# A change to a kernel

A Trainium2 kernel in raw Bass. Each change is traced through the code before it is run; then its result is given, and at the end why.

## The inputs

From the reference program:

~~~python
kernel_name = 'mk_adj_resnorm_d2_adj_r2_8d173a'
~~~

The reference program's inputs, by name, type and shape:

~~~text
x: float32 [64, 128, 256]
adj: int32 [128, 128]
L0_gnn_W_heads: float32 [4, 256, 256]
L0_gnn_a_heads: float32 [4, 512]
L0_gnn_W_out: float32 [1024, 256]
L0_gnn_a_out: float32 [512]
L0_gnn_w1: float32 [256, 256]
L0_gnn_b1: float32 [256]
L0_gnn_w2: float32 [256, 256]
L0_gnn_b2: float32 [256]
L0_gnn_ln_gamma: float32 [256]
L0_gnn_ln_beta: float32 [256]
L1_gnn_Wq: float32 [256, 256]
L1_gnn_bq: float32 [256]
L1_gnn_Wk: float32 [256, 256]
L1_gnn_bk: float32 [256]
L1_gnn_Wv: float32 [256, 256]
L1_gnn_bv: float32 [256]
L1_gnn_Wo: float32 [256, 256]
L1_gnn_bo: float32 [256]
~~~

## The kernel

This version passes the check below. Parts that the changes do not touch are left out, as marked.

~~~python
from contextlib import ExitStack
import concourse.bass as bass
from concourse import mybir
F32 = mybir.dt.float32
F32R = mybir.dt.float32r
BF16 = mybir.dt.bfloat16
I32 = mybir.dt.int32
ALU = mybir.AluOpType
ACT = mybir.ActivationFunctionType
AX = mybir.AxisListType.X
P = 128
F = 256
KC = F // P
G = 2
HA = 4
O1 = HA * F
K1 = O1 // P
HM = 8
DH = F // HM
RT = P // DH
OB = HM // RT
MASKED = -1e11
SLOPE = 0.01
EPS = 1e-5
# ... lines 25 to 39 stand in the diff
class Count:
    def __init__(self, base, step=0, turn=None):
        self.base, self.step, self.turn = base, step, turn
    def plus(self, n):
        return Count(self.base + n, self.step, self.turn)
    def times(self, n):
        return Count(self.base * n, self.step * n, self.turn)
    def half(self):
        return Count(self.base // 2, self.step // 2, self.turn)
    def value(self):
        return self.base if self.turn is None else self.turn * self.step + self.base
def build(nc, x, xT, adj, W_heads, a_heads, W_out, a_out, w1, b1, w2, b2, ln_gamma, ln_beta,
          WqT, bq, WkT, bk, WvT, bv, WoT, bo, eye, pick, pick2, out):
    NB = x.shape[0]
    NG = NB // G
    FULL = LAGS["E"] + 2
# ... lines 56 to 59 left out
    with ExitStack() as ctx:
        def sb(name, shape, dt=F32):
            return ctx.enter_context(nc.sbuf_tensor(name, shape, dt))
# ... lines 63 to 65 left out
        wf_w = parts("wf_w", [P, KC, P])
        wo_w = parts("wo_w", [P, K1, F + 2])
        w1_w = parts("w1_w", [P, KC, F])
        w2_w = parts("w2_w", [P, KC, F])
        wq_w = parts("wq_w", [P, KC, F])
        wk_w = parts("wk_w", [P, KC, F])
# ... lines 72 to 74 left out
        ident_r = sb("ident_r", [P, P], F32R)
# ... lines 76 to 81 left out
        colsum = sb("colsum", [P, F + 2])
# ... lines 83 to 88 left out
        bq_c = sb("bq_c", [P, OB])
        bk_c = sb("bk_c", [P, OB])
# ... lines 91 to 93 left out
        x_t = parts("x_t", [P, KC, G, P])
        f_t = sb("f_t", [LOW + 2 * HA, G, P], F32R)
        add_p = sb("add_p", [P, HA, G, P])
        add_max = sb("add_max", [P, HA * G])
# ... lines 98 to 103 left out
        gat_gp = parts("gat_gp", [P, G, K1, P])
        wh2 = sb("wh2", [P, G, F + 2])
        f2 = sb("f2", [P, G, 4])
        f2_t = sb("f2_t", [4, G, P], F32R)
# ... lines 108 to 114 left out
        gat2_g = shared[:, 512:1024].rearrange("p (k b n) -> p k b n", k=KC, b=G)
        y2 = shared[:, 1024:2048].rearrange("p (a b n) -> p a b n", a=2, b=G)
        gat2_gp = parts("gat2_gp", [P, KC, G, P])
        hid = sb("hid", [P, KC, G, P])
        hid_p = parts("hid_p", [P, KC, G, P])
        y = sb("y", [P, G, F])
        stats = sb("stats", [P, G, 6])
        mv = sb("mv", [P, G, 2])
# ... lines 123 to 132 left out
        x1_t = parts("x1_t", [P, KC, G, P])
        q_s = sb("q_s", [P, OB, G, P])
        k_s = sb("k_s", [P, OB, G, P])
        v_s = sb("v_s", [P, G, HM, DH + 1])
        qk_p = sb("qk_p", [P, RT, OB, G, P])
        qk_max = sb("qk_max", [P, RT, OB * G])
# ... lines 139 to 141 left out
        mha_t = parts("mha_t", [P, KC, G, P])
        stats2 = sb("stats2", [P, G, 6])
        mv2 = sb("mv2", [P, 2, G, 2])
        vare2 = sb("vare2", [P, G])
        rstd2 = sb("rstd2", [P, G])
        out_s = sb("out_s", [P, 2, G, F])
# ... lines 148 to 163 left out
        bank = {"d0": ctx.enter_context(nc.psum_tensor("d0", [P, 1024], F32)),
                "d1": ctx.enter_context(nc.psum_tensor("d1", [P, 1024], F32))}
        for name in ("b4", "b5", "b6", "b7"):
            bank[name] = ctx.enter_context(nc.psum_tensor(name, [P, 512], F32))
        def at(product):
            return bank[PLACE[product]]
# ... lines 170 to 174 left out
        pe_done = sems("ffn1_done f_t_done qk_scores_done_0 qk_scores_done_1 ffn2_done add_scores_done_0 "
                    "add_scores_done_1 wh2_done_0 wh2_done_1 wh_done_0 wh_done_1 f2_t_done add2_scores_done "
                    "p2_t_done qk_probs_t_done_0 qk_probs_t_done_1 p_t_done_0 p_t_done_1 x1_t_done gat2_done "
                    "mha_done_0 mha_done_1 gat_done_0 gat_done_1 q_done k_done mha_t_done v_done proj_done")
        act_done = sems("x_t_high hid_ready f_t_high qk_exp_0 qk_exp_1 add_exp wh_ready_0 wh_ready_1 add2_exp "
                     "p2_t_ready qk_pt_ready_0 qk_pt_ready_1 p_t_ready_0 p_t_ready_1 x1_t_high gat2_exp gat2_high "
                     "slope_0 slope_1 slope2 gat_exp_0 gat_exp_1 q_ready k_ready mha_t_high")
        dve_done = sems("x_t_low hid_high hid_low f_t_low qk_max_0 qk_max_1 qk_sub_0 qk_sub_1 y_ready y_stats y_mv "
                     "leaky_0 leaky_1 add_max_ready add_sub y_scaled y_added y1_stats y1_mv wh2_ready_0 wh2_ready_1 "
                     "f2_high f2_low add_sum_ready add_rec_ready add_norm x1_ready f2_t_ready leaky2 "
                     "add2_max_ready add2_sub add2_sum_ready add2_rec_ready add2_norm x1_t_low gat2_ready "
                     "gat2_low mha_rec_0 mha_rec_1 mha_ready_0 mha_ready_1 gat_ready_0 gat_ready_1 gat_high_0 "
                     "gat_high_1 mha_t_low v_ready y2_ready y2_stats y2_mv out_ready")
        pool_done = sems("xb_ready vare_ready rstd_ready vare1_ready rstd1_ready vare2_ready rstd2_ready x1b_ready "
# ... lines 189 to 191 left out
        stored = [ctx.enter_context(nc.semaphore(f"stored_{i}")) for i in range(2)]
# ... lines 193 to 200 left out
        def flat(t, names):
            return t.rearrange(f"p {names} -> p ({names})")
# ... lines 203 to 216 left out
        def _(sp):
# ... lines 218 to 228 left out
            def body(g, live, it):
                if "A" in live:
                    par = g["A"].base % 2
                    if g["A"].base >= 2:
                        sp.wait_ge(dve_done["x_t_low"], g["A"].plus(-1).value())
                    sp.dma_start(x_in[:, par], xT[:, g["A"].value()]).then_inc(x_landed[par], 16)
                if "B" in live:
                    par = g["B"].base % 2
                    if g["B"].base >= 2:
                        sp.wait_ge(pool_done["xb_ready"], g["B"].plus(-1).value())
                    sp.dma_start(x_res[:, par], x_groups[:, g["B"].value()]).then_inc(xres_landed[par], 16)
                if "E" in live:
                    par = g["E"].base % 2
                    sp.wait_ge(dve_done["out_ready"], g["E"].plus(1).value())
                    sp.dma_start(out_groups[:, g["E"].value()], out_s[:, par]).then_inc(stored[par], 16)
            iterations(sp, body)
            for par in range(2):
                sp.wait_ge(stored[par], 16 * (NG // 2))
        @block.tensor
        def _(pe):
            def read(product, it):
                ring = [p for p in PRODUCTS if p[1] == PLACE[product]]
                here = [p[0] for p in ring].index(product)
                for back in range(1, 8 * len(ring)):
                    _, _, stage, last_read = ring[(here - back) % len(ring)]
                    before = it.plus((here - back) // len(ring) - LAGS[stage])
                    if it.turn is not None or 0 <= before.base < NG:
                        return by_name[last_read], before.plus(1).value()
                return weights_ready, 2
            pe.wait_ge(big_landed, 16 * 5)
            pe.wait_ge(set_pool, 5)
            pe.wait_ge(set_dve, 2 * K1)
            for k in range(K1):
                mm = pe.matmul(bank["b4"][:, 0:F + 2], ones[:], stage_wo[:, k, :], start=(k == 0), stop=(k == K1 - 1))
            mm.then_inc(set_pe, 1)
            pe.wait_ge(small_landed, 16 * (len(small_w) + 12))
            for fc in range(KC):
                for oc in range(KC):
                    mm = pe.matmul(bank["b5"][:, fc:fc + 1], small_stage(0)[:, oc, fc * P:(fc + 1) * P],
                                   ones[:, 0:1], start=(oc == 0), stop=(oc == KC - 1))
            mm.then_inc(set_pe, 1)
            pe.wait_ge(weights_ready, 2)
            def split_product(dst, lhs, rhs):
                n = len(lhs[0])
                for k in range(n):
                    for i, (a, b) in enumerate(((0, 0), (0, 1), (1, 0))):
                        mm = pe.matmul(dst, lhs[a][k], rhs[b][k], start=(k == 0 and i == 0),
                                       stop=(k == n - 1 and i == 2))
                return mm
            def chunks(pair, index):
                return [[index(t, k) for k in range(KC)] for t in pair]
# ... lines 280 to 303 stand in the diff
                    pe.wait_ge(*read("qk_scores_0", it))
                    pe.wait_ge(*read("qk_scores_1", it))
                    halves = [at("qk_scores_0"), at("qk_scores_1")]
                    tiles = [halves[r // 2][:, (r % 2) * 512:(r % 2 + 1) * 512] for r in range(RT)]
                    for r in range(RT):
                        pe.matmul(tiles[r], ident_b[:], mask4[:].rearrange("p a n -> p (a n)"), start=True, stop=True)
                    for ob in range(OB):
                        for b in range(G):
                            j = ob * G + b
                            for r in range(RT):
                                rows = slice(r * DH, (r + 1) * DH)
                                mm = pe.matmul(tiles[r][:, j * P:(j + 1) * P], q_s[rows, ob, b, :], k_s[rows, ob, b, :],
                                               start=False, stop=True, skip_group_check=True)
                                if j == OB * G - 1 and r == 1:
# ... lines 318 to 335 stand in the diff
                        pe.wait_ge(*read(f"add_scores_{hp}", it))
                        ps = at(f"add_scores_{hp}")
                        by_graph = ps[:].rearrange("p (h b m) -> p b h m", h=2, b=G)
                        pe.matmul(ps[:], ident_b[:], mask4[:].rearrange("p a n -> p (a n)"), start=True, stop=True)
                        for b in range(G):
                            pe.matmul(by_graph[:, b], f_t[:, b, :], pick_r[:, 2 * hp:2 * hp + 2, :],
                                      start=False, stop=False, skip_group_check=True)
                        for h in range(2):
                            mm = pe.matmul(ps[:, h * G * P:(h + 1) * G * P], pick_r[:, HA + 2 * hp + h, :],
# ... lines 345 to 359 stand in the diff
                    for half in range(2):
                        cols = slice(half * 512, (half + 1) * 512)
                        mm = split_product(ps[:, cols], chunks(x_t, lambda t, k: t[:, k, b, :]),
                                           chunks(wh_w, lambda t, k: t[:, k, cols]))
                    mm.then_inc(pe_done[f"wh_done_{b}"], 1)
                if A:
                    wh_product(0)
                if A:
                    wh_product(1)
                if C:
                    for half in range(2):
                        pe.wait_ge(*read(f"qk_probs_t_{half}", it))
                        ps = at(f"qk_probs_t_{half}")
                        pe.wait_ge(act_done[f"qk_exp_{half}"], n_c)
                        for r in range(2):
                            for j in range(OB * G):
                                c = (r * OB * G + j) * P
                                mm = pe.transpose(ps[:, c:c + P], qk_p[:, 2 * half + r, j // G, j % G, :], ident[:])
                        mm.then_inc(pe_done[f"qk_probs_t_done_{half}"], 1)
                if A:
                    pe.wait_ge(dve_done["add_norm"], n_a)
                    for hp in range(HA // 2):
                        pe.wait_ge(*read(f"p_t_{hp}", it))
# ... lines 383 to 387 left out
                        mm.then_inc(pe_done[f"p_t_done_{hp}"], 1)
                if B:
                    pe.wait_ge(*read("f2_t", it))
                    ps = at("f2_t")
                    pe.wait_ge(dve_done["f2_low"], n_b)
# ... lines 393 to 395 left out
                if D:
                    pe.wait_ge(*read("x1_t", it))
                    ps = at("x1_t")
                    pe.wait_ge(dve_done["x1_ready"], n_d)
# ... lines 400 to 404 left out
                if B:
                    pe.wait_ge(*read("add2_scores", it))
                    ps = at("add2_scores")
                    pe.wait_ge(dve_done["f2_t_ready"], n_b)
                    pe.matmul(ps[:, 0:G * P], ident_b[:], mask4[:, 0:G, :].rearrange("p a n -> p (a n)"),
                              start=True, stop=True)
                    for b in range(G):
                        pe.matmul(ps[:, b * P:(b + 1) * P], f2_t[:, b, :], pick2_r[:, 0, :], start=False, stop=False,
                                  skip_group_check=True)
                    pe.matmul(ps[:, 0:G * P], pick2_r[:, 1, :], f2_t[:].rearrange("p b n -> p (b n)"),
                              start=False, stop=True, skip_group_check=True).then_inc(pe_done["add2_scores_done"], 1)
                if C:
                    pe.wait_ge(act_done["qk_pt_ready_1"], n_c)
                    pe.wait_ge(dve_done["v_ready"], n_c)
                    for b in range(G):
                        pe.wait_ge(*read(f"mha_{b}", it))
                        ps = at(f"mha_{b}")
                        for h in range(HM):
# ... lines 423 to 439 stand in the diff
                    pe.wait_ge(dve_done["mha_ready_1"], n_c)
                    for kc in range(KC):
                        for b in range(G):
# ... lines 443 to 448 stand in the diff
                    pe.wait_ge(dve_done["add2_norm"], n_b)
                    for b in range(G):
                        mm = pe.transpose(ps[:, b * P:(b + 1) * P], add2_p[:, b, :], ident[:])
                    mm.then_inc(pe_done["p2_t_done"], 1)
                if D:
                    pe.wait_ge(*read("v", it))
                    ps = at("v")
                    for b in range(G):
                        mm = split_product(ps[:, b * F:(b + 1) * F], chunks(x1_t, lambda t, k: t[:, k, b, :]),
                                           chunks(wv_w, lambda t, k: t[:, k, :]))
                    mm.then_inc(pe_done["v_done"], 1)
                if C:
                    pe.wait_ge(*read("proj", it))
                    ps = at("proj")
                    pe.wait_ge(act_done["mha_t_high"], n_c)
                    pe.wait_ge(dve_done["mha_t_low"], n_c)
# ... lines 465 to 468 left out
                if B:
                    pe.wait_ge(*read("gat2", it))
                    ps = at("gat2")
                    pe.wait_ge(act_done["p2_t_ready"], n_b)
# ... lines 473 to 478 left out
                if A:
                    pe.wait_ge(act_done["p_t_ready_1"], n_a)
                    pe.wait_ge(act_done["wh_ready_1"], n_a)
                    for b in range(G):
                        pe.wait_ge(*read(f"gat_{b}", it))
# ... lines 484 to 490 left out
        def _(act):
            for dst, src in ((gamma_r, ln_gamma), (beta_r, ln_beta), (b2_r, b2), (bv_r, bv), (bo_r, bo)):
                act.dma_start(dst[:], src.rearrange("(a o) -> a o", a=1).broadcast_to([P, F])).then_inc(small_landed, 16)
            for dst, src in ((b1_c, b1), (bq_c, bq), (bk_c, bk)):
                act.dma_start(dst[:], src).then_inc(small_landed, 16)
# ... lines 496 to 509 left out
            def body(g, live, it):
                A, B, D, C = ("A" in live), ("B" in live), ("D" in live), ("C" in live)
                n_a, n_b, n_d, n_c = [g[stage].plus(1).value() for stage in "ABDC"]
                if A:
                    par = g["A"].base % 2
# ... lines 515 to 517 left out
                if D:
# ... lines 519 to 522 left out
                    a.then_inc(act_done["hid_ready"], 1)
                if A:
                    act.wait_ge(pe_done["f_t_done"], n_a)
                    act.activation(f_t[:].rearrange("p b n -> p (b n)"), at("f_t")[0:LOW + 2 * HA, 0:G * P], ACT.Copy)\
                        .then_inc(act_done["f_t_high"], 1)
                if C:
                    for half in range(2):
                        act.wait_ge(dve_done[f"qk_sub_{half}"], n_c)
                        t = qk_p[:, 2 * half:2 * half + 2].rearrange("p r o b m -> p (r o b m)")
                        act.activation(t, t, ACT.Exp, scale=float(DH) ** -0.5).then_inc(act_done[f"qk_exp_{half}"], 1)
                if A:
                    for hp in range(HA // 2):
                        act.wait_ge(pe_done[f"add_scores_done_{hp}"], n_a)
                        act.activation(flat(add_p[:, 2 * hp:2 * hp + 2], "h b m"), at(f"add_scores_{hp}")[:], ACT.Copy,
                                       scale=SLOPE).then_inc(act_done[f"slope_{hp}"], 1)
                if A:
                    act.wait_ge(dve_done["add_sub"], n_a)
                    t = add_p[:].rearrange("p h b m -> p (h b m)")
                    act.activation(t, t, ACT.Exp).then_inc(act_done["add_exp"], 1)
                def wh_copy(b):
                    act.wait_ge(pe_done[f"wh_done_{b}"], n_a)
# ... lines 544 to 548 left out
                if C:
                    for half in range(2):
                        act.wait_ge(pe_done[f"qk_probs_t_done_{half}"], n_c)
                        act.activation(qk_pt[:, 2 * half:2 * half + 2].rearrange("p r o b m -> p (r o b m)"),
                                       at(f"qk_probs_t_{half}")[:], ACT.Copy)\
                            .then_inc(act_done[f"qk_pt_ready_{half}"], 1)
                if A:
                    for hp in range(2):
                        act.wait_ge(pe_done[f"p_t_done_{hp}"], n_a)
                        act.activation(add_pt[:, 2 * hp:2 * hp + 2].rearrange("p h b m -> p (h b m)"),
                                       at(f"p_t_{hp}")[:], ACT.Copy)\
                            .then_inc(act_done[f"p_t_ready_{hp}"], 1)
                if D:
                    act.wait_ge(pe_done["x1_t_done"], n_d)
                    act.activation(x1_t[0][:].rearrange("p k b n -> p (k b n)"), at("x1_t")[:], ACT.Copy)\
                        .then_inc(act_done["x1_t_high"], 1)
                if B:
                    act.wait_ge(pe_done["add2_scores_done"], n_b)
                    act.activation(flat(add2_p[:], "b m"), at("add2_scores")[:, 0:G * P], ACT.Copy, scale=SLOPE)\
                        .then_inc(act_done["slope2"], 1)
# ... lines 569 to 586 stand in the diff
                        .then_inc(act_done["p2_t_ready"], 1)
                if B:
                    act.wait_ge(pe_done["gat2_done"], n_b)
                    act.activation(gat2_e.rearrange("p k b n -> p (k b n)"), at("gat2")[:], ACT.Exp,
                                   bias=-1.0).then_inc(act_done["gat2_exp"], 1)
                if B:
                    act.wait_ge(dve_done["gat2_ready"], n_b)
                    act.activation(gat2_gp[0][:], gat2_g, ACT.Copy).then_inc(act_done["gat2_high"], 1)
                if A:
                    act.wait_ge(pe_done["gat_done_0"], n_a)
                    act.activation(gat_e[:, 0, :], at("gat_0")[:], ACT.Exp, bias=-1.0).then_inc(act_done["gat_exp_0"], 1)
                if A:
                    act.wait_ge(pe_done["gat_done_1"], n_a)
                    act.activation(gat_e[:, 1, :], at("gat_1")[:], ACT.Exp, bias=-1.0).then_inc(act_done["gat_exp_1"], 1)
            iterations(act, body)
        @block.gpsimd
        def _(pool):
# ... lines 604 to 619 left out
            def body(g, live, it):
                A, D, C, E = ("A" in live), ("D" in live), ("C" in live), ("E" in live)
                n_a, n_d, n_c, n_e = [g[stage].plus(1).value() for stage in "ADCE"]
# ... lines 623 to 625 left out
                if D:
                    par = g["D"].base % 2
                    pool.wait_ge(xres_landed[par], g["D"].half().plus(1).times(16).value())
                    for b in range(G):
                        p = pool.tensor_tensor(xb[:, b], x_res[:, par, b], beta_r[:], ALU.add)
                    p.then_inc(pool_done["xb_ready"], 1)
# ... lines 632 to 646 left out
        def _(dve):
            done = [0]
# ... lines 649 to 654 left out
            def dot(dst, u, v):
                place = done[0] % 8
                if done[0] >= 8:
                    dve.wait_ge(set_dve, done[0] - 7)
# ... lines 659 to 670 left out
            dve.wait_ge(set_dve, done[0])
            dve.tensor_copy(stage_f[:, :, 0:2 * HA], wa[:])
            dve.tensor_copy(stage_f[:, :, LOW:LOW + 2 * HA], wa[:]).then_inc(score_vectors, 1)
# ... lines 674 to 682 left out
            dve.tensor_scalar(colsum[:, 0:F], bank["b4"][:, 0:F], -1.0, None, ALU.add)
            dve.tensor_copy(colsum[:, F:F + 2], bank["b4"][:, F:F + 2])
            dve.wait_ge(set_pe, 2)
            then(dve.tensor_tensor(b1_c[:], b1_c[:], bank["b5"][:, 0:KC], ALU.subtract))
            dve.tensor_scalar(b2_r[:], b2_r[:], -1.0, None, ALU.add)
            dve.memset(add2_max[:], 0.0).then_inc(weights_ready, 1)
            def row_stats(src, stats, ready):
                for b in range(G):
                    d = dve.bn_stats(stats[:, b], src[:, b])
                d.then_inc(ready, 1)
            def mean_variance(mv, stats, ready):
                for b in range(G):
                    d = dve.bn_aggr(mv[:, b], stats[:, b])
                d.then_inc(ready, 1)
            def body(g, live, it):
                A, B, D, C, E = ("A" in live), ("B" in live), ("D" in live), ("C" in live), ("E" in live)
                n_a, n_b, n_d, n_c, n_e = [g[stage].plus(1).value() for stage in "ABDCE"]
                if E:
                    dve.wait_ge(dve_done["y2_stats"], n_e)
                if A:
                    dve.wait_ge(act_done["x_t_high"], n_a)
                    dve.tensor_tensor(flat(x_t[1][:], "k b n"), x_in[:, g["A"].base % 2], flat(x_t[0][:], "k b n").bitcast(F32),
# ... lines 705 to 710 stand in the diff
                    dve.wait_ge(dve_done["hid_high"], n_d)
                    dve.tensor_tensor(flat(hid_p[1][:], "k b n"), flat(hid[:], "k b n"),
                                      flat(hid_p[0][:], "k b n").bitcast(F32), ALU.subtract).then_inc(dve_done["hid_low"], 1)
                if A:
                    dve.wait_ge(act_done["f_t_high"], n_a)
                    low = flat(f_t[LOW:LOW + 2 * HA], "b n")
# ... lines 717 to 740 stand in the diff
                                      b2_r[:].unsqueeze(1).broadcast_to([P, G, F]), ALU.add).then_inc(dve_done["y_ready"], 1)
                    dve.wait_ge(dve_done["y_ready"], n_d)
# ... lines 743 to 770 stand in the diff
                        d = dve.scalar_tensor_tensor(out=y[:, b], in0=y[:, b], scalar=mv[:, b, 0:1], in1=gamma_r[:],
                                                     op0=ALU.subtract, op1=ALU.mult)
                    d.then_inc(dve_done["y_scaled"], 1)
                    dve.wait_ge(dve_done["y_scaled"], n_d)
                    for b in range(G):
                        d = dve.scalar_tensor_tensor(out=y[:, b], in0=y[:, b], scalar=rstd[:, b:b + 1], in1=xb[:, b],
                                                     op0=ALU.mult, op1=ALU.add)
                    d.then_inc(dve_done["y_added"], 1)
                    dve.wait_ge(dve_done["y_added"], n_d)
                    row_stats(y, stats1, dve_done["y1_stats"])
                    dve.wait_ge(dve_done["y1_stats"], n_d)
                if A:
                    dve.wait_ge(act_done["add_exp"], n_a)
                    p3 = add_p[:].rearrange("p h b m -> p (h b) m")
                    dve.tensor_reduce(add_sum[:], p3, AX, ALU.add).then_inc(dve_done["add_sum_ready"], 1)
                if D:
                    mean_variance(mv1, stats1, dve_done["y1_mv"])
                if A:
                    dve.wait_ge(dve_done["add_sum_ready"], n_a)
                    dve.reciprocal(add_rec[:], add_sum[:]).then_inc(dve_done["add_rec_ready"], 1)
                    dve.wait_ge(dve_done["add_rec_ready"], n_a)
                    dve.tensor_tensor(p3, p3, add_rec[:].unsqueeze(2).broadcast_to([P, HA * G, P]), ALU.mult)\
                        .then_inc(dve_done["add_norm"], 1)
                if B:
                    wh2_values(1)
                    dve.wait_ge(dve_done["wh2_ready_1"], n_b)
                    dve.tensor_copy(f2[:, :, 0:2].bitcast(F32R), wh2[:, :, F:F + 2]).then_inc(dve_done["f2_high"], 1)
                    dve.wait_ge(dve_done["f2_high"], n_b)
                    dve.tensor_tensor(f2[:, :, 2:4], wh2[:, :, F:F + 2], f2[:, :, 0:2], ALU.subtract)\
                        .then_inc(dve_done["f2_low"], 1)
                if D:
                    dve.wait_ge(pool_done["rstd1_ready"], n_d)
# ... lines 803 to 806 left out
                if B:
                    dve.wait_ge(pe_done["f2_t_done"], n_b)
                    dve.tensor_copy(flat(f2_t[:], "b n"), at("f2_t")[0:4, 0:G * P]).then_inc(dve_done["f2_t_ready"], 1)
                if D:
                    dve.wait_ge(act_done["x1_t_high"], n_d)
                    dve.tensor_tensor(flat(x1_t[1][:], "k b n"), at("x1_t")[:], flat(x1_t[0][:], "k b n").bitcast(F32),
                                      ALU.subtract).then_inc(dve_done["x1_t_low"], 1)
                if B:
                    dve.wait_ge(act_done["slope2"], n_b)
                    p2 = flat(add2_p[:], "b m")
                    dve.tensor_tensor(p2, at("add2_scores")[:, 0:G * P], p2, ALU.max).then_inc(dve_done["leaky2"], 1)
                    dve.wait_ge(dve_done["leaky2"], n_b)
                    dve.tensor_reduce(add2_max[:], add2_p[:], AX, ALU.max).then_inc(dve_done["add2_max_ready"], 1)
                    dve.wait_ge(dve_done["add2_max_ready"], n_b)
                    dve.tensor_tensor(add2_p[:], add2_p[:], add2_max[:].unsqueeze(2).broadcast_to([P, G, P]),
                                      ALU.subtract).then_inc(dve_done["add2_sub"], 1)
                    dve.wait_ge(act_done["add2_exp"], n_b)
                    dve.tensor_reduce(add2_sum[:], add2_p[:], AX, ALU.add).then_inc(dve_done["add2_sum_ready"], 1)
                    dve.wait_ge(dve_done["add2_sum_ready"], n_b)
                    dve.reciprocal(add2_rec[:], add2_sum[:]).then_inc(dve_done["add2_rec_ready"], 1)
                    dve.wait_ge(dve_done["add2_rec_ready"], n_b)
                    dve.tensor_tensor(add2_p[:], add2_p[:], add2_rec[:].unsqueeze(2).broadcast_to([P, G, P]),
                                      ALU.mult).then_inc(dve_done["add2_norm"], 1)
                if C:
                    for b in range(G):
                        dve.wait_ge(pe_done[f"mha_done_{b}"], n_c)
                        o3 = at(f"mha_{b}")[:, 0:HM * (DH + 1)].rearrange("p (h d) -> p h d", h=HM)
                        dve.reciprocal(mha_rec[:, b], o3[:, :, DH]).then_inc(dve_done[f"mha_rec_{b}"], 1)
                        dve.wait_ge(dve_done[f"mha_rec_{b}"], n_c)
# ... lines 836 to 838 left out
                if C:
                    dve.wait_ge(act_done["mha_t_high"], n_c)
                    dve.tensor_tensor(flat(mha_t[1][:], "k b n"), at("mha_t")[:], flat(mha_t[0][:], "k b n").bitcast(F32),
                                      ALU.subtract).then_inc(dve_done["mha_t_low"], 1)
                if D:
                    dve.wait_ge(pe_done["v_done"], n_d)
                    dve.tensor_tensor(v_s[:, :, :, 0:DH], at("v")[:].rearrange("p (b h d) -> p b h d", b=G, h=HM),
                                      bv_r[:].rearrange("p (h d) -> p h d", h=HM).unsqueeze(1)
                                      .broadcast_to([P, G, HM, DH]), ALU.add).then_inc(dve_done["v_ready"], 1)
                if C:
                    par = g["C"].base % 2
                    dve.wait_ge(pe_done["proj_done"], n_c)
                    dve.wait_ge(pool_done["x1b_ready"], n_c)
                    dve.tensor_tensor(y2[:, par], at("proj")[:].rearrange("p (b n) -> p b n", b=G), x1b[:, par],
                                      ALU.add).then_inc(dve_done["y2_ready"], 1)
                    dve.wait_ge(dve_done["y2_ready"], n_c)
                    row_stats(y2[:, par], stats2, dve_done["y2_stats"])
                if B:
# ... lines 857 to 862 stand in the diff
                                             op0=ALU.min, op1=ALU.max).then_inc(dve_done[f"gat_ready_{b}"], 1)
                    dve.wait_ge(dve_done[f"gat_ready_{b}"], n_a)
                    dve.tensor_copy(flat(gat_gp[0][:, b], "k n"), gat_g[:, b])\
# ... lines 866 to 876 stand in the diff
           L0_gnn_b2, L0_gnn_ln_gamma, L0_gnn_ln_beta, L1_gnn_Wq, L1_gnn_bq, L1_gnn_Wk, L1_gnn_bk, L1_gnn_Wv,
           L1_gnn_bv, L1_gnn_Wo, L1_gnn_bo):
    import numpy as np
    import concourse.bacc as bacc
    from concourse.bass_utils import run_bass_kernel_spmd
    pick = np.zeros((LOW + 2 * HA, 2 * HA, P), np.float32)
    for c in range(2 * HA):
        pick[[c, LOW + c], c] = 1.0
    pick2 = np.zeros((4, 2, P), np.float32)
    for c in range(2):
        pick2[[c, 2 + c], c] = 1.0
    def columns(v):
        return np.asarray(v).reshape(-1, P).T
    x_t = np.asarray(x).reshape(-1, G, P, KC, P).transpose(4, 0, 3, 1, 2).reshape(P, -1, KC * G * P)
    arrays = {
        "x": x, "xT": x_t, "adj": adj, "W_heads": L0_gnn_W_heads, "a_heads": L0_gnn_a_heads, "W_out": L0_gnn_W_out,
# ... lines 893 to 907 left out
~~~

## The check

Each version is built for the chip and then run in the instruction-level simulator with its race detector on. The run must end, and the outputs must be finite and agree with the reference within bounds. A version can fail by a data race, a semaphore race, a deadlock, NaN or inf, wrong values, a read of memory that it has not written, or a refusal by the build. The simulator fills memory that was never written with NaN and refuses most reads of bytes that still belong to an earlier tile.

## Change 1, to the kernel above

~~~diff
--- before.py
+++ after.py
@@ -25,15 +25,15 @@
 LAGS = {"A": 0, "B": 1, "D": 2, "C": 3, "E": 4}
 LOW = 32
 PRODUCTS = [
-    ("ffn1", "b5", "D", "hid_ready"), ("f_t", "b6", "A", "f_t_low"), ("qk_scores_0", "d0", "C", "qk_sub_0"),
-    ("qk_scores_1", "d1", "C", "qk_sub_1"), ("ffn2", "b7", "D", "y_ready"), ("add_scores_0", "b4", "A", "leaky_0"),
-    ("add_scores_1", "b5", "A", "leaky_1"), ("wh2_0", "b6", "B", "wh2_ready_0"), ("wh2_1", "b7", "B", "wh2_ready_1"),
+    ("qk_scores_0", "d0", "C", "qk_sub_0"), ("qk_scores_1", "d1", "C", "qk_sub_1"), ("ffn1", "b5", "D", "hid_ready"),
+    ("f_t", "b4", "A", "f_t_low"), ("wh2_0", "b6", "B", "wh2_ready_0"), ("add_scores_0", "b4", "A", "leaky_0"),
+    ("add_scores_1", "b5", "A", "leaky_1"), ("ffn2", "b7", "D", "y_ready"), ("wh2_1", "b6", "B", "wh2_ready_1"),
     ("wh_0", "d0", "A", "wh_ready_0"), ("wh_1", "d1", "A", "wh_ready_1"), ("qk_probs_t_0", "d0", "C", "qk_pt_ready_0"),
-    ("qk_probs_t_1", "d1", "C", "qk_pt_ready_1"), ("p_t_0", "b5", "A", "p_t_ready_0"),
-    ("p_t_1", "b6", "A", "p_t_ready_1"), ("f2_t", "b7", "B", "f2_t_ready"), ("x1_t", "b4", "D", "x1_t_low"),
-    ("add2_scores", "b7", "B", "leaky2"), ("mha_0", "b5", "C", "mha_ready_0"), ("mha_1", "b6", "C", "mha_ready_1"),
-    ("q", "b4", "D", "q_ready"), ("k", "b7", "D", "k_ready"), ("mha_t", "b5", "C", "mha_t_low"),
-    ("p2_t", "b4", "B", "p2_t_ready"), ("v", "b6", "D", "v_ready"), ("proj", "b5", "C", "y2_ready"),
+    ("qk_probs_t_1", "d1", "C", "qk_pt_ready_1"), ("p_t_0", "b4", "A", "p_t_ready_0"),
+    ("p_t_1", "b5", "A", "p_t_ready_1"), ("f2_t", "b7", "B", "f2_t_ready"), ("x1_t", "b6", "D", "x1_t_low"),
+    ("add2_scores", "b7", "B", "leaky2"), ("mha_0", "b4", "C", "mha_ready_0"), ("mha_1", "b5", "C", "mha_ready_1"),
+    ("q", "b6", "D", "q_ready"), ("mha_t", "b4", "C", "mha_t_low"), ("k", "b7", "D", "k_ready"),
+    ("p2_t", "b5", "B", "p2_t_ready"), ("v", "b6", "D", "v_ready"), ("proj", "b4", "C", "y2_ready"),
     ("gat2", "b7", "B", "gat2_ready"), ("gat_0", "d0", "A", "gat_ready_0"), ("gat_1", "d1", "A", "gat_ready_1"),
 ]
 PLACE = {product: place for product, place, _, _ in PRODUCTS}
@@ -280,24 +280,6 @@
             def body(g, live, it):
                 A, B, D, C = ("A" in live), ("B" in live), ("D" in live), ("C" in live)
                 n_a, n_b, n_d, n_c = [g[stage].plus(1).value() for stage in "ABDC"]
-                if D:
-                    pe.wait_ge(*read("ffn1", it))
-                    ps = at("ffn1")
-                    pe.wait_ge(act_done["gat2_high"], n_d)
-                    pe.wait_ge(dve_done["gat2_low"], n_d)
-                    for fc in range(KC):
-                        mm = split_product(ps[:, fc * F:(fc + 1) * F],
-                                           chunks(w1_w, lambda t, k: t[:, k, fc * P:(fc + 1) * P]),
-                                           chunks(gat2_gp, lambda t, k: t[:, k].rearrange("p b n -> p (b n)")))
-                    mm.then_inc(pe_done["ffn1_done"], 1)
-                if A:
-                    pe.wait_ge(*read("f_t", it))
-                    ps = at("f_t")
-                    pe.wait_ge(act_done["x_t_high"], n_a)
-                    pe.wait_ge(dve_done["x_t_low"], n_a)
-                    mm = split_product(ps[:, 0:G * P], chunks(wf_w, lambda t, k: t[:, k, :]),
-                                       chunks(x_t, lambda t, k: t[:, k].rearrange("p b n -> p (b n)")))
-                    mm.then_inc(pe_done["f_t_done"], 1)
                 if C:
                     pe.wait_ge(act_done["q_ready"], n_c)
                     pe.wait_ge(act_done["k_ready"], n_c)
@@ -318,18 +300,33 @@
                                     mm.then_inc(pe_done["qk_scores_done_0"], 1)
                     mm.then_inc(pe_done["qk_scores_done_1"], 1)
                 if D:
-                    pe.wait_ge(*read("ffn2", it))
-                    ps = at("ffn2")
-                    pe.wait_ge(dve_done["hid_low"], n_d)
-                    for b in range(G):
-                        split_product(ps[:, b * F:(b + 1) * F], chunks(hid_p, lambda t, k: t[:, k, b, :]),
-                                      chunks(w2_w, lambda t, k: t[:, k, :]))
-                        for oc in range(KC):
-                            for part in gat2_gp:
-                                mm = pe.matmul(ps[:, b * F + oc * P:b * F + (oc + 1) * P], part[:, oc, b, :], ident_r[:],
-                                               start=False, stop=(part is gat2_gp[1]),
-                                               skip_group_check=True)
-                    mm.then_inc(pe_done["ffn2_done"], 1)
+                    pe.wait_ge(*read("ffn1", it))
+                    ps = at("ffn1")
+                    pe.wait_ge(act_done["gat2_high"], n_d)
+                    pe.wait_ge(dve_done["gat2_low"], n_d)
+                    for fc in range(KC):
+                        mm = split_product(ps[:, fc * F:(fc + 1) * F],
+                                           chunks(w1_w, lambda t, k: t[:, k, fc * P:(fc + 1) * P]),
+                                           chunks(gat2_gp, lambda t, k: t[:, k].rearrange("p b n -> p (b n)")))
+                    mm.then_inc(pe_done["ffn1_done"], 1)
+                if A:
+                    pe.wait_ge(*read("f_t", it))
+                    ps = at("f_t")
+                    pe.wait_ge(act_done["x_t_high"], n_a)
+                    pe.wait_ge(dve_done["x_t_low"], n_a)
+                    mm = split_product(ps[:, 0:G * P], chunks(wf_w, lambda t, k: t[:, k, :]),
+                                       chunks(x_t, lambda t, k: t[:, k].rearrange("p b n -> p (b n)")))
+                    mm.then_inc(pe_done["f_t_done"], 1)
+                def wh2_product(b):
+                    pe.wait_ge(*read(f"wh2_{b}", it))
+                    ps = at(f"wh2_{b}")
+                    pe.wait_ge(dve_done[f"gat_high_{b}"], n_b)
+                    pe.wait_ge(pool_done[f"gat_low_{b}"], n_b)
+                    mm = split_product(ps[:, 0:F + 2], [[t[:, b, k, :] for k in range(K1)] for t in gat_gp],
+                                       [[t[:, k, :] for k in range(K1)] for t in wo_w])
+                    mm.then_inc(pe_done[f"wh2_done_{b}"], 1)
+                if B:
+                    wh2_product(0)
                 if A:
                     pe.wait_ge(dve_done["f_t_low"], n_a)
                     for hp in range(HA // 2):
@@ -345,15 +342,21 @@
                                            f_t[:].rearrange("p b n -> p (b n)"), start=False, stop=True,
                                            skip_group_check=True)
                         mm.then_inc(pe_done[f"add_scores_done_{hp}"], 1)
-                if B:
-                    for b in range(G):
-                        pe.wait_ge(*read(f"wh2_{b}", it))
-                        ps = at(f"wh2_{b}")
-                        pe.wait_ge(dve_done[f"gat_high_{b}"], n_b)
-                        pe.wait_ge(pool_done[f"gat_low_{b}"], n_b)
-                        mm = split_product(ps[:, 0:F + 2], [[t[:, b, k, :] for k in range(K1)] for t in gat_gp],
-                                           [[t[:, k, :] for k in range(K1)] for t in wo_w])
-                        mm.then_inc(pe_done[f"wh2_done_{b}"], 1)
+                if D:
+                    pe.wait_ge(*read("ffn2", it))
+                    ps = at("ffn2")
+                    pe.wait_ge(dve_done["hid_low"], n_d)
+                    for b in range(G):
+                        split_product(ps[:, b * F:(b + 1) * F], chunks(hid_p, lambda t, k: t[:, k, b, :]),
+                                      chunks(w2_w, lambda t, k: t[:, k, :]))
+                        for oc in range(KC):
+                            for part in gat2_gp:
+                                mm = pe.matmul(ps[:, b * F + oc * P:b * F + (oc + 1) * P], part[:, oc, b, :], ident_r[:],
+                                               start=False, stop=(part is gat2_gp[1]),
+                                               skip_group_check=True)
+                    mm.then_inc(pe_done["ffn2_done"], 1)
+                if B:
+                    wh2_product(1)
                 def wh_product(b):
                     pe.wait_ge(*read(f"wh_{b}", it))
                     ps = at(f"wh_{b}")
@@ -423,17 +426,18 @@
                             mm = pe.matmul(ps[:, h * (DH + 1):(h + 1) * (DH + 1)], qk_pt[:, h % RT, h // RT, b, :],
                                            v_s[:, b, h, :], start=True, stop=True)
                         mm.then_inc(pe_done[f"mha_done_{b}"], 1)
-                if D:
+                def qk_product(name, w):
                     pe.wait_ge(act_done["x1_t_high"], n_d)
                     pe.wait_ge(dve_done["x1_t_low"], n_d)
-                    for name, w, done in (("q", wq_w, pe_done["q_done"]), ("k", wk_w, pe_done["k_done"])):
-                        pe.wait_ge(*read(name, it))
-                        ps = at(name)
-                        for ob in range(OB):
-                            mm = split_product(ps[:, ob * F:(ob + 1) * F],
-                                               chunks(w, lambda t, k: t[:, k, ob * P:(ob + 1) * P]),
-                                               chunks(x1_t, lambda t, k: t[:, k].rearrange("p b n -> p (b n)")))
-                        mm.then_inc(done, 1)
+                    pe.wait_ge(*read(name, it))
+                    ps = at(name)
+                    for ob in range(OB):
+                        mm = split_product(ps[:, ob * F:(ob + 1) * F],
+                                           chunks(w, lambda t, k: t[:, k, ob * P:(ob + 1) * P]),
+                                           chunks(x1_t, lambda t, k: t[:, k].rearrange("p b n -> p (b n)")))
+                    mm.then_inc(pe_done[f"{name}_done"], 1)
+                if D:
+                    qk_product("q", wq_w)
                 if C:
                     pe.wait_ge(*read("mha_t", it))
                     ps = at("mha_t")
@@ -443,6 +447,8 @@
                             c = (kc * G + b) * P
                             mm = pe.transpose(ps[:, c:c + P], mha[:, b, kc * P:(kc + 1) * P], ident[:])
                     mm.then_inc(pe_done["mha_t_done"], 1)
+                if D:
+                    qk_product("k", wk_w)
                 if B:
                     pe.wait_ge(*read("p2_t", it))
                     ps = at("p2_t")
@@ -569,18 +575,20 @@
                     act.wait_ge(dve_done["add2_sub"], n_b)
                     t = add2_p[:].rearrange("p b m -> p (b m)")
                     act.activation(t, t, ACT.Exp).then_inc(act_done["add2_exp"], 1)
-                if D:
-                    for name, dst, bias, done, ready in (("q", q_s, bq_c, pe_done["q_done"], act_done["q_ready"]),
-                                                         ("k", k_s, bk_c, pe_done["k_done"], act_done["k_ready"])):
-                        act.wait_ge(done, n_d)
-                        for ob in range(OB):
-                            a = act.activation(dst[:, ob].rearrange("p b n -> p (b n)"), at(name)[:, ob * F:(ob + 1) * F],
-                                               ACT.Identity, bias=bias[:, ob:ob + 1])
-                        a.then_inc(ready, 1)
+                def add_bias(name, dst, bias):
+                    act.wait_ge(pe_done[f"{name}_done"], n_d)
+                    for ob in range(OB):
+                        a = act.activation(dst[:, ob].rearrange("p b n -> p (b n)"), at(name)[:, ob * F:(ob + 1) * F],
+                                           ACT.Identity, bias=bias[:, ob:ob + 1])
+                    a.then_inc(act_done[f"{name}_ready"], 1)
+                if D:
+                    add_bias("q", q_s, bq_c)
                 if C:
                     act.wait_ge(pe_done["mha_t_done"], n_c)
                     act.activation(mha_t[0][:].rearrange("p k b n -> p (k b n)"), at("mha_t")[:], ACT.Copy)\
                         .then_inc(act_done["mha_t_high"], 1)
+                if D:
+                    add_bias("k", k_s, bk_c)
                 if B:
                     act.wait_ge(pe_done["p2_t_done"], n_b)
                     act.activation(add2_pt[:].rearrange("p b n -> p (b n)"), at("p2_t")[:, 0:G * P], ACT.Copy)\
@@ -705,6 +713,17 @@
                                       ALU.subtract).then_inc(dve_done["x_t_low"], 1)
                 if E:
                     mean_variance(mv2[:, g["E"].base % 2], stats2, dve_done["y2_mv"])
+                def qk_less_max(half):
+                    dve.wait_ge(pe_done[f"qk_scores_done_{half}"], n_c)
+                    s3 = at(f"qk_scores_{half}")[:].rearrange("p (j m) -> p j m", m=P)
+                    mx = flat(qk_max[:, 2 * half:2 * half + 2], "r j")
+                    dve.tensor_reduce(mx, s3, AX, ALU.max).then_inc(dve_done[f"qk_max_{half}"], 1)
+                    dve.wait_ge(dve_done[f"qk_max_{half}"], n_c)
+                    dve.tensor_tensor(qk_p[:, 2 * half:2 * half + 2].rearrange("p r o b m -> p (r o b) m"), s3,
+                                      mx.unsqueeze(2).broadcast_to([P, 2 * OB * G, P]), ALU.subtract)\
+                        .then_inc(dve_done[f"qk_sub_{half}"], 1)
+                if C:
+                    qk_less_max(0)
                 if D:
                     dve.wait_ge(act_done["hid_ready"], n_d)
                     dve.tensor_copy(hid_p[0][:], hid[:]).then_inc(dve_done["hid_high"], 1)
@@ -717,24 +736,25 @@
                     dve.tensor_tensor(low, at("f_t")[LOW:LOW + 2 * HA, 0:G * P], low.bitcast(F32), ALU.subtract)\
                         .then_inc(dve_done["f_t_low"], 1)
                 if C:
-                    for half in range(2):
-                        dve.wait_ge(pe_done[f"qk_scores_done_{half}"], n_c)
-                        s3 = at(f"qk_scores_{half}")[:].rearrange("p (j m) -> p j m", m=P)
-                        mx = flat(qk_max[:, 2 * half:2 * half + 2], "r j")
-                        dve.tensor_reduce(mx, s3, AX, ALU.max).then_inc(dve_done[f"qk_max_{half}"], 1)
-                        dve.wait_ge(dve_done[f"qk_max_{half}"], n_c)
-                        dve.tensor_tensor(qk_p[:, 2 * half:2 * half + 2].rearrange("p r o b m -> p (r o b) m"), s3,
-                                          mx.unsqueeze(2).broadcast_to([P, 2 * OB * G, P]), ALU.subtract)\
-                            .then_inc(dve_done[f"qk_sub_{half}"], 1)
-                if E:
-                    par = g["E"].base % 2
-                    dve.wait_ge(pool_done["rstd2_ready"], n_e)
-                    if g["E"].base >= 2:
-                        dve.wait_ge(stored[par], g["E"].half().times(16).value())
-                    for b in range(G):
-                        d = dve.tensor_scalar(out_s[:, par, b], y2[:, par, b], mv2[:, par, b, 0:1], rstd2[:, b:b + 1],
-                                              ALU.subtract, ALU.mult)
-                    d.then_inc(dve_done["out_ready"], 1)
+                    qk_less_max(1)
+                if A:
+                    for hp in range(HA // 2):
+                        dve.wait_ge(act_done[f"slope_{hp}"], n_a)
+                        p2 = flat(add_p[:, 2 * hp:2 * hp + 2], "h b m")
+                        dve.tensor_tensor(p2, at(f"add_scores_{hp}")[:], p2, ALU.max)\
+                            .then_inc(dve_done[f"leaky_{hp}"], 1)
+                elif D:
+                    mean_variance(mv, stats, dve_done["y_mv"])
+                if A:
+                    dve.wait_ge(dve_done["leaky_1"], n_a)
+                    p3 = add_p[:].rearrange("p h b m -> p (h b) m")
+                    dve.tensor_reduce(add_max[:], p3, AX, ALU.max).then_inc(dve_done["add_max_ready"], 1)
+                def wh2_values(b):
+                    dve.wait_ge(pe_done[f"wh2_done_{b}"], n_b)
+                    dve.tensor_tensor(wh2[:, b], at(f"wh2_{b}")[:, 0:F + 2], colsum[:], ALU.subtract)\
+                        .then_inc(dve_done[f"wh2_ready_{b}"], 1)
+                if B:
+                    wh2_values(0)
                 if D:
                     dve.wait_ge(pe_done["ffn2_done"], n_d)
                     dve.tensor_tensor(y[:], at("ffn2")[:].rearrange("p (b n) -> p b n", b=G),
@@ -743,28 +763,21 @@
                     row_stats(y, stats, dve_done["y_stats"])
                     dve.wait_ge(dve_done["y_stats"], n_d)
                 if A:
-                    for hp in range(HA // 2):
-                        dve.wait_ge(act_done[f"slope_{hp}"], n_a)
-                        p2 = flat(add_p[:, 2 * hp:2 * hp + 2], "h b m")
-                        dve.tensor_tensor(p2, at(f"add_scores_{hp}")[:], p2, ALU.max)\
-                            .then_inc(dve_done[f"leaky_{hp}"], 1)
-                        if D and hp == 0:
-                            mean_variance(mv, stats, dve_done["y_mv"])
-                elif D:
-                    mean_variance(mv, stats, dve_done["y_mv"])
-                def wh2_values(b):
-                    dve.wait_ge(pe_done[f"wh2_done_{b}"], n_b)
-                    dve.tensor_tensor(wh2[:, b], at(f"wh2_{b}")[:, 0:F + 2], colsum[:], ALU.subtract)\
-                        .then_inc(dve_done[f"wh2_ready_{b}"], 1)
-                if B:
-                    wh2_values(0)
-                if A:
-                    dve.wait_ge(dve_done["leaky_1"], n_a)
                     p3 = add_p[:].rearrange("p h b m -> p (h b) m")
-                    dve.tensor_reduce(add_max[:], p3, AX, ALU.max).then_inc(dve_done["add_max_ready"], 1)
                     dve.wait_ge(dve_done["add_max_ready"], n_a)
                     dve.tensor_tensor(p3, p3, add_max[:].unsqueeze(2).broadcast_to([P, HA * G, P]), ALU.subtract)\
                         .then_inc(dve_done["add_sub"], 1)
+                if D:
+                    mean_variance(mv, stats, dve_done["y_mv"])
+                if E:
+                    par = g["E"].base % 2
+                    dve.wait_ge(pool_done["rstd2_ready"], n_e)
+                    if g["E"].base >= 2:
+                        dve.wait_ge(stored[par], g["E"].half().times(16).value())
+                    for b in range(G):
+                        d = dve.tensor_scalar(out_s[:, par, b], y2[:, par, b], mv2[:, par, b, 0:1], rstd2[:, b:b + 1],
+                                              ALU.subtract, ALU.mult)
+                    d.then_inc(dve_done["out_ready"], 1)
                 if D:
                     dve.wait_ge(pool_done["rstd_ready"], n_d)
                     for b in range(G):
@@ -857,6 +870,10 @@
                     dve.wait_ge(act_done["gat2_exp"], n_b)
                     dve.scalar_tensor_tensor(out=flat(gat2_g, "k b n"), in0=flat(gat2_e, "k b n"), scalar=1.0,
                                              in1=at("gat2")[:], op0=ALU.min, op1=ALU.max).then_inc(dve_done["gat2_ready"], 1)
+                if B:
+                    dve.wait_ge(act_done["gat2_high"], n_b)
+                    dve.tensor_tensor(flat(gat2_gp[1][:], "k b n"), flat(gat2_g, "k b n"),
+                                      flat(gat2_gp[0][:], "k b n").bitcast(F32), ALU.subtract).then_inc(dve_done["gat2_low"], 1)
                 def gat(b):
                     dve.wait_ge(act_done[f"gat_exp_{b}"], n_a)
                     dve.scalar_tensor_tensor(out=gat_g[:, b], in0=gat_e[:, b], scalar=1.0, in1=at(f"gat_{b}")[:],
@@ -866,11 +883,6 @@
                         .then_inc(dve_done[f"gat_high_{b}"], 1)
                 if A:
                     gat(0)
-                if B:
-                    dve.wait_ge(act_done["gat2_high"], n_b)
-                    dve.tensor_tensor(flat(gat2_gp[1][:], "k b n"), flat(gat2_g, "k b n"),
-                                      flat(gat2_gp[0][:], "k b n").bitcast(F32), ALU.subtract).then_inc(dve_done["gat2_low"], 1)
-                if A:
                     gat(1)
             iterations(dve, body)
 def kernel(x, adj, L0_gnn_W_heads, L0_gnn_a_heads, L0_gnn_W_out, L0_gnn_a_out, L0_gnn_w1, L0_gnn_b1, L0_gnn_w2,
~~~

### Trace

1. The hunks, in order.
 - PRODUCTS: reordered, and re-banked on b4 to b7.
 - PE: `ffn1` and `f_t` move behind the qk scores; `wh2` splits into `wh2_product(0)` and `(1)`, with `ffn2` between them after the add scores.
 - PE: `qk_product` splits q and k around `mha_t`.
 - ACT: `add_bias` splits q and k in the same way.
 - DVE: `qk_less_max` is split around the hid and f_t work. The leaky pair and `add_max` move up. `wh2_values(0)` moves before the `ffn2` evacuation. The E block moves later. `mean_variance(mv, stats, y_mv)` changes place.
 - DVE tail: `gat2_low` moves before `gat(0)`.

2. Does the PE issue order still match each bank's ring, which `read` uses?
 - b4: f_t, add_scores_0, p_t_0, mha_0, mha_t, proj.
 - b5: ffn1, add_scores_1, p_t_1, mha_1, p2_t.
 - b6: wh2_0, wh2_1, x1_t, q, v.
 - b7: ffn2, f2_t, add2_scores, k, gat2.
 - d0 and d1: qk_scores, wh, qk_probs_t, gat.
 The printed PE blocks run in that order. `wh2_1` on b6 waits for `wh2_ready_0`, and `v` waits for `q_ready`. Each ring predecessor is earlier in code, so every reuse waits for its last reader.

3. Do sizes fit the new places? wh2 needs F+2 = 258 columns, x1_t, q and k 512, mha 8*33 = 264. Each b bank holds 512 fp32 columns, one 2 KiB bank. qk_scores, wh, probs and gat stay on the 1024-column d places. No overflow.

4. Can the split order form a cycle in a middle trip? PE runs qk scores, ffn1, f_t, wh2_0, add_scores, ffn2, wh2_1. DVE runs x_t_low, qk half 0, hid, f_t_low, qk half 1, leaky, add_max, wh2_0, y.
 - `wh2_1` needs `wh2_ready_0`, which DVE reaches after `leaky_1`. That needs `slope_1` from ACT, after `add_scores_done_1`, which PE issued earlier.
 - ACT waits for both `qk_sub` halves before the slopes. DVE delivers half 1 after `f_t_low`, and ACT gave `f_t_high` before.
 - `wh` needs d0 free through `qk_sub_0`. That precedes it.
 - k on b7 needs `leaky2`. DVE reaches it after x1_t_low, with no need of k.
 - ACT takes q, mha_t, k, p2_t, and PE issues them in that order.
 No cycle appears.

5. Tail of DVE: `gat2_low` waits for `gat2_high` and now precedes `gat(0)`. ACT gives `gat2_high` before `gat_exp_0`, so nothing is held up. The bytes come from `gat2_g` as before, and this closes.

6. E block: `out_s[:, par]` still waits for `rstd2_ready` and `stored[par]`. It reads `y2[:, par]` and `mv2[:, par]`, and stage C's write of y2 comes later in the same body, at the other parity. The SP store still waits for `out_ready`. No new hazard.

7. The removed line `if D and hp == 0: mean_variance(mv, stats, dve_done["y_mv"])` came after the row statistics. Now the code has
 `elif D: mean_variance(mv, stats, dve_done["y_mv"])`
 attached to the moved `if A` block, and later an unconditional
 `if D: mean_variance(mv, stats, dve_done["y_mv"])`.
 Does any trip take both? The first needs D live and A not. LAGS give A lag 0 and D lag 2. With A live (trips 2 to NG-1), only the later one runs, after `y_stats >= n_d`; y_mv gains one per trip. That part is sound.

8. Drain trips NG and NG+1 have D live (groups NG-2 and NG-1) without A. At trip NG, n_d = NG-1 and y_mv stands at NG-2. The `elif` call runs before `dve.wait_ge(pe_done["ffn2_done"], n_d)` and before `row_stats(y, stats, ...)`. It re-aggregates the previous group's stats into mv and raises y_mv to NG-1. After the new stats, the second call writes mv again and raises y_mv to NG.

9. Who reads mv on the strength of that count? The names `vare_ready` and `rstd_ready` are in `pool_done`, and DVE waits for `rstd_ready` before it scales. The Pool lines for vare are left out, but `y_mv` has no printed waiter, so the statistic's handoff to Pool through `y_mv >= n_d` is the evident use. With the early increment that wait is met while mv still holds the old group's values. Pool's read and DVE's second `bn_aggr` into mv then have nothing printed between them: DVE waits for ffn2_done, y_ready, y_stats and, if B is live, wh2_done_0, none of which is a vare or rstd count.

10. Could another wait order Pool's read before the second write? The DVE wait for `rstd2_ready` stands after the second call. ffn2_done comes from PE, which waits for `hid_low`; PE's `gat_low_*` waits belong to its stage B, cover Pool's stage A work of the trip before and are absent at trip NG+1. At trip NG+1, n_d = NG and y_mv is already NG from the previous trip, so Pool's wait is met before even the early call, and both DVE writes of mv are unordered with it.

11. DVE itself then reads `mv[:, b, 0:1]` as a scalar after `rstd_ready >= n_d`. That wait formerly covered the mv write through y_mv. Now it covers only the early one. The Trainium skill's VectorE page says that a same-engine read-after-write of a per-partition scalar without a semaphore can read stale data, so the second write to this read is also uncovered.

12. Values: rstd would come from the old variance in some schedules, so the last groups' layer norm would also be finite but wrong. The unordered accesses to mv come with it, and a race detector sees them in the same trip, before outputs are compared. The increments of y_mv are all DVE's in queue order, so the wait meets a definite count; a semaphore race is the weaker reading. Deadlock is not implied, since extra increments only release waits.

13. Forecast: the rings, banks and queue orders close. The duplicated mean and variance in the drain trips leaves mv written a second time against Pool's read and DVE's own scalar read without order. A data race is expected first, with wrong values as the next possibility.

Verdict before the run: it fails with a data race (chance of passing: 4 in 100).

### Result

The version failed with a data race.

~~~text
RaceCondition: Single-core race (core 0)
WRITE(mv) without proper synchronization with prior op READ(mv) which is Pool instruction #383, but this WRITE is only synchronized with Pool instructions through #377.
Prior Instruction I-3450 :  PL TensorTensor wait:S[y_mv]>=31 out=[dt.float32@vare_set:[[2, 128], [1, 2]]] in=[dt.float32@mv_set+1:[[4, 128], [2, 2]], dt.float32@eps_set:[[2, 128], [1, 2]]] op=AluOpType.add  update:S[vare_ready]++1
Current Instruction I-4337 : DVE BNStatsAggregate wait:S[y_stats]>=31 out=[dt.float32@mv_set:[[4, 128], [1, 2]]] in=[dt.float32@stats_set:[[12, 128], [1, 6]]] 
~~~

## Trying a fix

Steps 8 and 9 found it. Pool's `y_mv>=31` read of `mv` is released by the `elif D` aggregation; I-4337, behind `y_stats>=31`, is the second one, in the first trip without A. The repair keeps only the later call, which follows the fresh statistics.

~~~diff
--- before.py
+++ after.py
@@ -744,6 +744,4 @@
                         dve.tensor_tensor(p2, at(f"add_scores_{hp}")[:], p2, ALU.max)\
                             .then_inc(dve_done[f"leaky_{hp}"], 1)
-                elif D:
-                    mean_variance(mv, stats, dve_done["y_mv"])
                 if A:
                     dve.wait_ge(dve_done["leaky_1"], n_a)
~~~

Each live D trip now aggregates once, after `y_stats >= n_d`, so `y_mv` reaches `n_d` only with the new `mv`, and the next write follows the previous trip's `rstd_ready` wait. No wait loses its increment, since the later call runs with or without A. What remains is a second fault hidden in the drain trips, for instance around the moved E block; the printed waits show none. Chance of passing: 90 in 100.

The patched version passed the check.

The run confirms the patch: the repaired version passed in the simulator, and it was not run on a chip. It cures the fault, because the call that remains is reached in every trip with D live and follows the wait for `y_stats`. It adds no wait and keeps every move of the change. That `rstd_ready` covers Pool's read of `mv` rests on Pool lines that are left out.

## Why change 1 failed

The rule is in the code: `y_mv` must rise once per D group, after that group's `y_stats`. In the starting kernel the `elif` call was the alternative to the call inside the A loop, and both stood behind `row_stats`, so one call ran per trip with D live.

A chip could compute wrong values too: the early count can release Pool onto the old variance, and the Trainium skill's page "Trainium Architecture — The Big Picture" calls unsynchronised concurrent access to the same memory a real hazard.

The trace in hindsight. The forecast of a data race was right. Steps 8 and 9 decided it: the message's 31 is the count of trip NG if NG is 32 (inferred). Step 9 guessed the waiter, since Pool's lines are left out: "the evident use"; the message prints that wait.

Step 2 is false in "Each ring predecessor is earlier in code": the first product of each of the six rings follows the ring's last one from an earlier trip (`f_t` waits for `proj`'s `y2_ready`), which `read` handles through `// len(ring)`.

Step 11's missing semaphore is real, but the VectorE page says that one intervening DVE op removes the stale read, and E's `tensor_scalar` pair stands between in trips NG and NG+1. Its "Now it covers only the early one" holds at trip NG alone: at trip NG+1 the count was reached in the trip before, so neither write is covered. In the patched version `rstd_ready` again follows the only write.

To carry over. When a call that increments a semaphore is moved out of an if/elif pair in a software pipeline, count its increments in the fill and drain trips too, where one stage is live without the other, and check that each follows its own group's data.
